# A change to a kernel

A Trainium2 kernel in raw Bass. Each change is traced through the code before it is run; then its result is given, and at the end why.

## The inputs

From the reference program:

~~~python
kernel_name = 'mk_vit_tower_d1_tok_img768_r4_3ce28e'
~~~

The reference program's inputs, by name, type and shape:

~~~text
x: float32 [64, 3, 64, 64]
L0_tok_gamma: float32 [3840]
L0_tok_beta: float32 [3840]
L0_tok_W: float32 [3840, 192]
L0_tok_b: float32 [192]
L0_attn_W_qkv: float32 [192, 576]
L0_attn_b_qkv: float32 [576]
L0_attn_W_proj: float32 [192, 192]
L0_attn_b_proj: float32 [192]
L0_attn_W_gp: float32 [192, 49]
L0_attn_alpha: float32 []
L0_ffn_v_w: float32 [192]
L0_ffn_v_b: float32 []
L0_ffn_gate_w: float32 [192, 8]
L0_ffn_gate_b: float32 [8]
L0_ffn_w1: float32 [8, 192, 768]
L0_ffn_b1: float32 [8, 768]
L0_ffn_w2: float32 [8, 768, 192]
L0_ffn_b2: float32 [8, 192]
L0_ffn_out_w: float32 [2, 192]
L0_ffn_out_b: float32 [192]
L0_ffn_bk_scale: float32 [192]
~~~

## The kernel

This version passes the check below. Parts that the changes do not touch are left out, as marked.

~~~python
from contextlib import ExitStack
import concourse.bass as bass
from concourse import mybir
F32 = mybir.dt.float32
F32R = mybir.dt.float32r
BF16 = mybir.dt.bfloat16
I32 = mybir.dt.int32
U32 = mybir.dt.uint32
ACT = mybir.ActivationFunctionType
ALU = mybir.AluOpType
AX = mybir.AxisListType
P = 128
IMAGES, PLACES, D = 64, 16, 192
TOKENS = IMAGES * PLACES
TILES = TOKENS // P
HALF = TILES // 2
SPLIT = 2
HT = HALF * P
LO = 128
HI = D - LO
SHIFTS = 5
FEATURES = 3840
CHUNKS = 8
INNER = 6
ORDER = (0, 6, 1, 7, 2, 3, 4, 5)
# ... lines 26 to 32 stand in the diff
VG = D + GROUPS
VGE = VG + VG % 2
E, F = 8, 768
FC = F // P
FH = F // 2
TOP = 2
BLOCKS = (TOP * TOKENS - E) // P + E
EVEN = BLOCKS + BLOCKS % 2
BCOLS = EVEN + 2
FAR = 2 * TOP * TOKENS
PAIRS = E // 2
BR = E
# ... lines 45 to 58 left out
C_PART = C_TILE + TOP * TILES
C_OFF = C_PART + 1
C_ALL = C_OFF + P
def tower(nc, pixels, mult_w, edge_w, gammas_betas, tok_b, wqkv, wpg, b_proj, alpha, gate, w1, bias1, w2, b2, spec_w, bk,
          consts, out):
    hn2_rows = nc.dram_tensor("hn2_rows", (TOKENS, D), F32, kind="Internal").ap()
    with ExitStack() as ctx:
# ... lines 66 to 69 left out
        bank = [ctx.enter_context(nc.psum_tensor(f"bank{i}", [P, 512], F32)) for i in range(5, 8)]
        psT = ctx.enter_context(nc.psum_tensor("psT", [P, 4, 512], F32))
        psE = ctx.enter_context(nc.psum_tensor("psE", [P, 512], F32))
        b0, b1, b2k, b3 = (psT[:, i, :] for i in range(4))
        b4 = psE[:, :]
        b5, b6, b7 = (t[:, :] for t in bank)
        cst = sb("cst", [P, C_ALL])
        sizes = [2 * TOKENS, TOKENS, 2 * D, CHUNKS * (D + 1), D, P, 840]
        with ExitStack() as lent:
            X = lent.enter_context(nc.sbuf_tensor("X", [P, CHUNKS, TOKENS], F32))
            early = lent.enter_context(nc.sbuf_tensor("early", [P, sum(sizes)], F32))
            tah, tal, tbb, tbh = (lent.enter_context(nc.sbuf_tensor(n, [P, TOKENS], F32R))
# ... lines 82 to 84 left out
        with ExitStack() as lent:
            gah, gal, gbb, gbl = (lent.enter_context(nc.sbuf_tensor(n, [P, VGE], F32R))
                                  for n in ("gah", "gal", "gbb", "gbl"))
# ... lines 88 to 93 stand in the diff
        sqsum = part[1]
        We = part[2].rearrange("p (a n) -> p a n", a=2)[0:EDGE]
        weff = part[3].rearrange("p (a n) -> p a n", a=CHUNKS)
        bacc = part[4]
        one = part[5]
        gb = sb("gb", [P, (2 * SHIFTS + 1) * CHUNKS])
        gam, bet = (gb[:, i * CHUNKS * SHIFTS:(i + 1) * CHUNKS * SHIFTS].rearrange("p (c s) -> p c s", c=CHUNKS)
                    for i in range(2))
        mult = gb[:, 2 * CHUNKS * SHIFTS:]
        tokb = sb("tokb", [P, D])
        g_sb = sb("g_sb", [P, D])
        bw_sb = sb("bw_sb", [P, D])
# ... lines 106 to 118 left out
        sd = sb("sd", [P, TILES])
        warm = sb("warm", [P, 1])
# ... lines 121 to 129 stand in the diff
        wpb = sb("wpb", [HI, VG])
        wvTa = sb("wvTa", [P, D + 1])
# ... lines 132 to 135 left out
        qk = sb("qk", [P, 4, TOKENS])
        q0, k0, q1, k1 = qk[:, 0], qk[:, 1], qk[0:HI, 2], qk[0:HI, 3]
        hg = qk[:, 0, 0:F]
        hT = qk[:, 1, 0:F].rearrange("p (c n) -> p c n", n=P)
# ... lines 140 to 147 left out
        Wt = attn[:, 0:INNER * SHIFTS * D].rearrange("p (a s n) -> p a s n", a=INNER, s=SHIFTS)
# ... lines 149 to 168 left out
        before = sb("before", [P, E * TILES])
# ... lines 170 to 177 left out
        JH, JB = TOP * TILES * P // 2, TOP * TILES * BCOLS
        ohoff = shared[:, 0:JH].bitcast(BF16).rearrange("p (r n) -> p r n", n=P)
# ... lines 180 to 183 left out
        wtab = shared[:, JH + JB:JH + JB + 3 * JB // 2].bitcast(BF16).rearrange("p (r a n) -> p r a n", a=3, n=BCOLS)
# ... lines 185 to 193 left out
        nblk = sb("nblk", [1, 4], I32)
# ... lines 195 to 213 left out
        ysb = (g_sb, bw_sb, *(hn[:, i, :] for i in range(4)))
        gate_ps = (b2k, b3)
        o_ps = ((b2k, b3), (b6, b5))
        vg = psT[:, 2:4, :].rearrange("p a (b n) -> p a b n", b=2)
        ident = cst[:, C_ID:C_ID + P]
        diag = cst[:, C_DIAG:C_DIAG + P]
        ones = cst[:, C_ONE:C_ONE + P]
# ... lines 221 to 227 stand in the diff
            a_ge pe_hgT v_hgT pe_y v_y d_scatter pe_base v_out v_gidx
            p_pass v_sq p_done d_lo p_b1 v_xl t_col p_clear a_q1 p_q1 a_g1 p_g1 a_t v_t v_cw
            p_cw pe_wtab v_wslot d_base p_tabr v_gid v_gwm a_vps a_g a_hi v_blk a_tabr a_top v_top a_hn
            v_nmr v_hnb v_var a_sd v_off pe_sc p_lo p_grow""".split()
        S = {n: sem(n) for n in names}
        d_x = [sem(f"d_x{c}") for c in range(CHUNKS)]
        d_wa = [sem(f"d_wa{i}") for i in range(PAIRS)]
        d_wb = [sem(f"d_wb{i}") for i in range(PAIRS)]
        d_w = [sem(f"d_w{c}") for c in range(CHUNKS)]
        block = ctx.enter_context(nc.Block())
        @block.sync
        def _(sp):
            sp.dma_start(gb[:, :], gammas_betas).then_inc(S["s_gb"], 16)
            for c in ORDER:
                k = CROWS[c]
                if c < INNER:
                    sp.dma_start(Wt[:, c, :, :], mult_w[c]).then_inc(d_w[c], 16)
                else:
                    sp.dma_start(We[:, c - INNER, :], edge_w[c - INNER]).then_inc(d_w[c], 16)
                sp.dma_start(X[0:k, c, :], pixels[c, 0:k, :]).then_inc(d_x[c], 16)
            sp.dma_start(cst[:, :], consts).then_inc(S["s_cst"], 16)
            sp.dma_start(tokb[:, :], tok_b.partition_broadcast(P)).then_inc(S["s_tokb"], 16)
            sp.dma_start(wqa[:, :], wqkv[0:LO]).then_inc(S["s_qkv"], 16)
            sp.dma_start(wqb[:, :], wqkv[LO:]).then_inc(S["s_qkv"], 16)
            sp.dma_start(wpa[:, :], wpg[0:LO]).then_inc(S["s_wp"], 16)
            sp.dma_start(wpb[:, :], wpg[LO:]).then_inc(S["s_wp"], 16)
            sp.dma_start(bpr[:, :], b_proj.partition_broadcast(P)).then_inc(S["s_bpr"], 16)
            sp.dma_start(sig[:, 0:1], alpha.partition_broadcast(P)).then_inc(S["s_alpha"], 16)
            sp.dma_start(wgate[:, :], gate[0:LO]).then_inc(S["s_gate"], 16)
            sp.dma_start(wgateb[:, :], gate[LO:]).then_inc(S["s_gate"], 16)
            sp.dma_start(last_w[0:E, :], b2).then_inc(S["s_sw"], 16)
# ... lines 259 to 265 stand in the diff
                for i in range(2):
                    sp.dma_start(w1p[i * HI:(i + 1) * HI, pair, BL, :],
                                 w1[pair, LO:D, :].rearrange("e p f -> p e f")).then_inc(d_wb[g], 16)
# ... lines 269 to 274 stand in the diff
            sp.wait_ge(S["pe_o"], 2)
            sp.wait_ge(S["p_hb"], 2)
            for e in range(E):
                sp.dma_start(w2s[:, e * FC:(e + 1) * FC, :],
                             w2[e].rearrange("(p c) d -> p c d", c=FC)).then_inc(S["s_w2"], 16)
            sp.wait_ge(S["p_ones"], 4)
            sp.wait_ge(S["v_feat"], 1)
            for r in range(2):
                sp.dma_start(rows_last[E + r:E + r + 1, :].rearrange("r (b n) -> r b n", n=PLACES),
                             z[:, r, :]).then_inc(S["d_feat"], 16)
            for f in range(2):
                sp.wait_ge(S["v_out"], 2 * f + 2)
                sp.dma_start(out[f * HT:(f + 1) * HT].rearrange("(t p) d -> p t d", p=P),
                             hb[:, half[f], :]).then_inc(S["d_base"], 16)
            sp.wait_ge(S["d_base"], 32)
        @block.gpsimd
        def _(pool):
            pool.memset(hnTb[HI:HI + 1, :], 1.0).then_inc(S["p_ones"], 1)
# ... lines 293 to 301 left out
            def low_parts(src_a, src_b, ah, al, bb, bl, high, done):
                pool.wait_ge(S[high], 4)
                pool.tensor_tensor(al, src_a, ah.bitcast(F32), ALU.subtract).then_inc(S[done], 1)
                pool.wait_ge(S[done], 1)
                pool.tensor_tensor(bl[0:HI], src_b[0:HI], bb[0:HI].bitcast(F32), ALU.subtract).then_inc(S[done], 1)
                pool.wait_ge(S[done], 2)
                pool.tensor_tensor(bl[96:97], src_b[HI:HI + 1], bl[HI:HI + 1].bitcast(F32),
                                   ALU.subtract).then_inc(S[done], 1)
                pool.wait_ge(S[done], 3)
            low_parts(wqa[:, 0:2 * D], wqb[:, 0:2 * D], qah[:, :], qal[:, :], qbb[:, :], qbl[:, :], "a_q1", "p_q1")
            def low_of_pair(g, low, rows):
# ... lines 313 to 323 stand in the diff
            for i, g in enumerate((gah, gal, gbb, gbl)):
                pool.memset(g[:, VG:VGE].bitcast(F32), 0.0).then_inc(S["p_clear"], 1)
# ... lines 326 to 330 left out
            pool.wait_ge(S["v_h"], 2)
            pool.wait_ge(S["v_hnb"], 2)
            for f in range(2):
                pool.tensor_tensor(hb[:, half[f], :], h[:, half[f], :],
                                   bpr[:, :].unsqueeze(1).broadcast_to([P, HALF, D]),
                                   ALU.add).then_inc(S["p_hb"], 1)
            pool.wait_ge(S["p_hb"], 2)
            for e in THIN_POOL:
# ... lines 339 to 344 stand in the diff
            low_of_pair(1, BL, HI)
            low_of_pair(2, BL, HI)
            for i, b in enumerate((b1h, b1l)):
                pool.dma_start(w1p[HI + i:HI + i + 1, :, BL, :], b.bitcast(F32)).then_inc(S["d_bias"], 16)
# ... lines 349 to 351 left out
            done = [0]
            def grown(ins):
                done[0] += 1
                ins.then_inc(S["p_grow"], 1)
                pool.wait_ge(S["p_grow"], done[0])
# ... lines 357 to 370 left out
            pool.tensor_tensor(tabr[:, :, 1, :], ohblk[:, :, :],
                               cst[:, C_TILE:C_TILE + TOP * TILES].unsqueeze(2).broadcast_to([P, TOP * TILES, BCOLS]),
                               ALU.mult).then_inc(S["p_tabr"], 1)
# ... lines 374 to 381 stand in the diff
            def gather(b, parity, index, copied):
                pool.wait_ge(S["pe_xT"], b - 1)
# ... lines 384 to 388 left out
            def scatter(b, index, rows, earlier):
# ... lines 390 to 394 left out
                pool.indirect_dma_start(out, bass.IndirectOffsetOnAxis(index, 0), rows[:, :], None,
                                        bounds_check=last_row, oob_is_err=False, compute_op=ALU.add
                                        ).then_inc(S["d_scatter"], 16)
# ... lines 398 to 403 stand in the diff
            pool.wait_ge(S["p_cw"], 1)
            pool.tensor_tensor(cwr[:, 0, :], weight, cwb[:, 0, :], ALU.subtract).then_inc(S["p_cw"], 1)
            pool.wait_ge(S["p_cw"], 2)
            pool.tensor_copy(cwb[:, 1, :], cwr[:, 0, :]).then_inc(S["p_cw"], 1)
            pool.wait_ge(S["p_cw"], 3)
            pool.tensor_tensor(cwr[:, 1, :], cwr[:, 0, :], cwb[:, 1, :], ALU.subtract).then_inc(S["p_cw"], 1)
            pool.wait_ge(S["p_cw"], 4)
# ... lines 411 to 416 stand in the diff
                                   ALU.mult).then_inc(S["p_cw"], 1)
                pool.wait_ge(S["p_cw"], 6 + i)
# ... lines 419 to 426 left out
            with pool.Fori(0, inner) as i:
# ... lines 428 to 431 left out
            gather(inner * 2 + 10, 0, cur[:, 0:1], inner * 2 + 1)
            for k in range(4):
                scatter(inner * 2 + 6 + k, cur[:, 2 + k % 2:3 + k % 2], ysb[k % 2], inner * 32 + 96 + 16 * k)
            pool.wait_ge(S["d_scatter"], inner * 32 + 160)
# ... lines 436 to 442 stand in the diff
                k = CROWS[c]
                act.activation(Xsq[0:k, i % 2, :], X[0:k, c, :], ACT.Square).then_inc(S["a_sq"], 1)
            def high_parts(src_a, src_b, ah, bb, bl, done):
                act.activation(ah, src_a, ACT.Copy).then_inc(S[done], 1)
                act.activation(bb[0:HI], src_b[0:HI], ACT.Copy).then_inc(S[done], 1)
                act.activation(bb[HI:P], src_b[0:HI], ACT.Copy).then_inc(S[done], 1)
                act.activation(bl[HI:HI + 1], src_b[HI:HI + 1], ACT.Copy).then_inc(S[done], 1)
# ... lines 450 to 459 stand in the diff
            def norm_rows(src, f):
                for t in range(f * HALF + SPLIT, (f + 1) * HALF):
                    act.activation(hn[:, t, :], src[:, t, :], ACT.Identity, bias=nmr[:, t:t + 1],
                                   scale=rstd[:, t:t + 1]).then_inc(S["a_hn"], 1)
# ... lines 464 to 472 left out
            act.activation(wvTa[:, :], b4[:, 0:D + 1], ACT.Copy).then_inc(S["a_wvT"], 1)
            act.activation(wvTb[:, :], b4[0:HI, 256:256 + D + 1], ACT.Copy).then_inc(S["a_wvT"], 1)
            def mixed_weights():
                act.wait_ge(S["pe_wg"], 1)
                act.activation(wga[:, :], b4[:, 0:VG], ACT.Copy).then_inc(S["a_wg"], 1)
                act.activation(wgb[:, :], b4[0:HI + 1, 256:256 + VG], ACT.Copy).then_inc(S["a_wg"], 1)
# ... lines 479 to 481 left out
            def high_rows(f, bank_a):
                act.wait_ge(S["pe_hT"], 2 * f + 1)
                act.activation(tah[:, cols[f]], bank_a, ACT.Copy).then_inc(S["a_t"], 1)
                act.wait_ge(S["pe_hT"], 2 * f + 2)
                act.activation(tbb[0:HI, cols[f]], b6[0:HI, :], ACT.Copy).then_inc(S["a_t"], 1)
                act.wait_ge(S["a_t"], 3 * f + 2)
                act.activation(tbh[0:HI, cols[f]], tbb[0:HI, cols[f]].bitcast(F32), ACT.Copy).then_inc(S["a_t"], 1)
# ... lines 489 to 498 left out
            act.wait_ge(S["v_h"], 2)
# ... lines 500 to 519 left out
            def share_values(f):
                act.wait_ge(S["a_vp"], f + 1)
                act.activation(vps[:, half[f], :], vp[:, half[f], :], ACT.Copy,
                               scale=sig[:, 3:4]).then_inc(S["a_vps"], 1)
# ... lines 524 to 526 left out
            def take_weights(f):
                act.wait_ge(S["pe_AT"], f + 1)
                act.activation(AT[:, half[f], :].rearrange("p t n -> p (t n)"), (b0, b1)[f],
                               ACT.Copy).then_inc(S["a_AT"], 1)
# ... lines 531 to 537 left out
            act.activation(sig[:, 1:2], sig[:, 0:1], ACT.Exp, scale=-1.0).then_inc(S["a_sig"], 1)
# ... lines 539 to 545 left out
            act.wait_ge(S["p_hb"], 2)
# ... lines 547 to 559 left out
            for f in range(2):
# ... lines 561 to 564 left out
                act.wait_ge(S["a_hn"], (f + 3) * (HALF - SPLIT))
                act.dma_start(hn2_rows[f * HT:(f + 1) * HT].rearrange("(t p) d -> p t d", p=P),
# ... lines 567 to 573 stand in the diff
            act.activation(slope[0:IMAGES, :], b4[0:IMAGES, 0:PLACES], ACT.Copy).then_inc(S["a_vT"], 1)
            act.activation(slope[IMAGES:P, ::-1], b4[0:IMAGES, 0:PLACES], ACT.Copy).then_inc(S["a_vT"], 1)
# ... lines 576 to 580 left out
            act.activation(tabr[:, :, 0, :], ohblk[:, :, :], ACT.Copy,
                           scale=cst[:, C_PART:C_PART + 1]).then_inc(S["a_tabr"], 1)
            for i in range(OFF_ACT):
                r = TOP * TILES - OFF_ACT + i
                act.activation(offsq[:, i, :], cst[:, C_OFF:C_OFF + P], ACT.Square, bias=slotf[:, r:r + 1],
                               scale=-1.0).then_inc(S["a_off"], 1)
            for i in range(OFF_ACT):
                r = TOP * TILES - OFF_ACT + i
                act.wait_ge(S["a_off"], OFF_ACT + i)
                act.activation(ohoff[:, r, :], offsq[:, i, :], ACT.Relu, bias=cst[:, C_ONE:C_ONE + 1],
                               scale=-1.0).then_inc(S["a_off"], 1)
            act.wait_ge(S["p_ones"], 4)
            for f in range(2):
                act.wait_ge(S["pe_combT"], f + 1)
                act.activation(rows_last[0:E, cols[f]], (b5, b6)[f][0:E, :], ACT.Copy).then_inc(S["a_combT"], 1)
            act.wait_ge(S["v_emap"], 1)
            n = act.value_load(nblk[0:1, 0:1], min_val=TOP * TOKENS // P, max_val=EVEN)
            def high_x(b):
                act.activation(xan[:, :], b7[:, 0:P], ACT.Copy, scale=-1.0).then_inc(S["a_xh"], 1)
                act.activation(xbb[0:HI, :], b7[0:HI, P:2 * P], ACT.Copy, scale=-1.0).then_inc(S["a_xh"], 1)
                act.wait_ge(S["a_xh"], b * 4 + 2)
                act.activation(xah[:, :], xan[:, :].bitcast(F32), ACT.Copy, scale=-1.0).then_inc(S["a_xh"], 1)
                act.activation(xbh[0:HI, :], xbb[0:HI, :].bitcast(F32), ACT.Copy, scale=-1.0).then_inc(S["a_xh"], 1)
# ... lines 604 to 626 left out
        def _(dve):
            count = [0]
            def link(ins):
                count[0] += 1
                ins.then_inc(S["v_chain"], 1)
                dve.wait_ge(S["v_chain"], count[0])
            dve.memset(one[:, :], 1.0).then_inc(S["v_one"], 1)
            link(dve.memset(sqsum[:, :], 0.0))
# ... lines 635 to 648 stand in the diff
                                         ALU.add).then_inc(S["v_acc"], 1)
            def sum_squares(i):
                k = CROWS[ORDER[i]]
                dve.wait_ge(S["a_sq"], i + 1)
                dve.wait_ge(S["v_sq"], i + 1)
                dve.scalar_tensor_tensor(sqsum[0:k], Xsq[0:k, i % 2, :], mult[0:k, ORDER[i]:ORDER[i] + 1], sqsum[0:k],
                                         ALU.mult, ALU.add).then_inc(S["v_sq"], 1)
            link(dve.memset(bacc[:, :], 0.0))
            made = added = 0
# ... lines 658 to 673 stand in the diff
                    sum_squares(n - 1)
            sum_squares(CHUNKS - 1)
            dve.wait_ge(S["s_cst"], 16)
            dve.tensor_copy(offb[:, :], cst[:, C_OFF:C_OFF + P]).then_inc(S["v_off"], 1)
# ... lines 678 to 683 stand in the diff
            link(dve.tensor_scalar(st[:, 0, :].rearrange("p (a b) -> p a b", b=2), tview[:, :, :, D], -1.0 / FEATURES,
                                   None, ALU.mult))
            link(dve.tensor_tensor(st[:, 1, :], st[:, 0, :], st[:, 0, :], ALU.mult))
            link(dve.scalar_tensor_tensor(st[:, 2, :], b4[:, 0:TILES], 1.0 / FEATURES, st[:, 1, :],
                                          ALU.mult, ALU.subtract))
            dve.tensor_scalar(st[:, 5, :], st[:, 2, :], EPS, None, ALU.add).then_inc(S["v_var"], 1)
# ... lines 690 to 698 stand in the diff
                                                   ALU.mult, ALU.add)
                link(ins)
                for t in range(f * HALF, (f + 1) * HALF):
                    ins = dve.scalar_tensor_tensor(h[:, t, :], tv[t][:, 0:D], st[:, 3, t:t + 1], ttmp[:, t, :],
                                                   ALU.mult, ALU.add)
# ... lines 704 to 710 stand in the diff
                for t in range(f * HALF, (f + 1) * HALF):
                    ins = dve.bn_stats(bn6[:, t, :], src[:, t, :])
                link(ins)
                for t in range(f * HALF, (f + 1) * HALF):
                    ins = dve.bn_aggr(mv[:, t, :], bn6[:, t, :])
                link(ins)
                dve.tensor_scalar(var[:, half[f]], mv[:, half[f], 1], EPS, None, ALU.add).then_inc(S["v_var"], 1)
                if between:
                    between()
# ... lines 720 to 724 left out
                for t in range(f * HALF, f * HALF + SPLIT):
                    ins = dve.tensor_scalar(hn[:, t, :], src[:, t, :], mv[:, t, 0:1], rstd[:, t:t + 1],
                                            ALU.subtract, ALU.mult)
                ins.then_inc(S["v_hnb"], 1)
            def low_rows(f, bank_a):
                dve.wait_ge(S["a_t"], 3 * f + 2)
                dve.tensor_tensor(tal[:, cols[f]], bank_a, tah[:, cols[f]].bitcast(F32), ALU.subtract)
                dve.tensor_tensor(tbb[HI:P, cols[f]], b6[0:HI, :], tbb[0:HI, cols[f]].bitcast(F32),
                                  ALU.subtract).then_inc(S["v_t"], 1)
# ... lines 734 to 738 left out
            def low_heads(f):
                dve.wait_ge(S["pe_qk"], 3 * f + 3)
                dve.tensor_copy(q1[:, cols[f]], b5[0:HI, :])
                dve.tensor_copy(k1[:, cols[f]], b5[HI:P, :]).then_inc(S["v_qk"], 1)
            def groups_less_max(f):
                dve.wait_ge(S["a_gelu"], f + 1)
                g = gw[:, half[f], :]
                link(dve.tensor_reduce(gred[:, 0, half[f]], g, AX.X, ALU.max))
                dve.tensor_tensor(g, g, gred[:, 0, half[f]].unsqueeze(2).broadcast_to([P, HALF, GROUPS]),
                                  ALU.subtract).then_inc(S["v_gsub"], 1)
# ... lines 749 to 805 left out
            for f in range(2):
                dve.wait_ge(S["pe_o"], f + 1)
                dve.wait_ge(S["p_hb"], f + 1)
                for i in range(2):
                    hv = hb[:, f * HALF + 2 * i:f * HALF + 2 * i + 2, :]
                    ins = dve.tensor_tensor(hv, o_ps[f][i].rearrange("p (b n) -> p b n", b=2)[:, :, 0:D], hv, ALU.add)
# ... lines 812 to 819 left out
            for t in range(TILES):
                ins = dve.max(m8[:, t, :], gv[:, t // HALF, t % HALF, 0:E])
# ... lines 822 to 827 left out
            for t in range(TILES):
                ins = dve.max_index(i8[:, t, :], m8[:, t, :], gv[:, t // HALF, t % HALF, 0:E])
            link(ins)
            for j in range(TOP):
                ins = dve.tensor_tensor(oh[:, j], i8[:, :, j].unsqueeze(2).broadcast_to([P, TILES, E]),
# ... lines 833 to 836 left out
            dve.tensor_tensor(lg[:, :, :].rearrange("p (f t) e -> p f t e", f=2), gv[:, :, :, 0:E],
                              by(m8[:, :, 0]).unsqueeze(3).broadcast_to([P, 2, HALF, E]),
                              ALU.subtract).then_inc(S["v_lsub"], 1)
            dve.tensor_tensor(best[:, :, :], m8[:, :, 0:TOP].rearrange("p t j -> p j t"),
                              m8[:, :, 0].unsqueeze(1).broadcast_to([P, TOP, TILES]),
                              ALU.subtract).then_inc(S["v_top"], 1)
# ... lines 843 to 855 left out
            link(dve.tensor_tensor(blk[:, 2, :], blk[:, 1, :], blk[:, 0, :], ALU.subtract))
            link(dve.scalar_tensor_tensor(slot[:, :, :], blk[:, 2, :].unsqueeze(2).broadcast_to([P, E, TILES]),
                                          float(P), rank[:, :, :], ALU.mult, ALU.add))
            for j in range(TOP):
                ins = dve.tensor_tensor(ohp[:, j], oh[:, j], slot[:, :, :].rearrange("p e t -> p t e"), ALU.mult)
            link(ins)
            with nc.allow_low_precision("whole numbers below 4096"):
                link(dve.tensor_reduce(sloti[:, 0, :], ohp[:, :, :, :].rearrange("p j t e -> p (j t) e"), AX.X,
                                       ALU.add))
            dve.tensor_scalar(sloti[:, 2, :], sloti[:, 0, :], -P, None, ALU.bitwise_and)
# ... lines 866 to 871 stand in the diff
            dve.sem_inc(S["v_blk"], 1)
            for r in range(JT - OFF_ACT):
                dve.tensor_scalar(ohoff[:, r, :], offb[:, :], slotf[:, r:r + 1], None,
                                  ALU.is_equal).then_inc(S["v_tabr"], 1)
            link(dve.tensor_tensor(emt[:, :, :],
                                   cst[0:1, C_BLK:C_BLK + BCOLS].unsqueeze(2).broadcast_to([1, BCOLS, E - 1]),
                                   blk[0:1, 1, 0:E - 1].unsqueeze(1).broadcast_to([1, BCOLS, E - 1]), ALU.is_ge))
            link(dve.tensor_scalar(nblk[:, 2:3], blk[0:1, 1, E - 1:E], 1.0, None, ALU.add))
            dve.tensor_reduce(emtf[:, :], emt[:, :, :], AX.X, ALU.add)
            link(dve.tensor_scalar(nblk[:, 0:1], nblk[:, 2:3], -2, None, ALU.bitwise_and))
# ... lines 882 to 889 left out
            dve.tensor_scalar(gid[:, :], gidr[:, :], TOKENS - 1, None, ALU.bitwise_and).then_inc(S["v_gid"], 1)
# ... lines 891 to 903 left out
            for j in range(TOP):
                ins = dve.tensor_tensor(combt[:, j], oh[:, j], cw[:, j, :].unsqueeze(2).broadcast_to([P, TILES, E]),
                                        ALU.mult)
            link(ins)
            dve.tensor_tensor(comb[:, :, :], combt[:, 0], combt[:, 1], ALU.add).then_inc(S["v_comb"], 1)
            dve.wait_ge(S["p_grow"], 3 + 2 * ON_POOL)
            def grow_chain(start, stop):
                for n in range(start, stop):
                    w = n + 1
# ... lines 913 to 919 stand in the diff
                link(dve.tensor_tensor(det[:, 0:2], top[:, PLACES:PLACES + 2], top[:, PLACES:PLACES + 2], ALU.mult))
                link(dve.tensor_tensor(det[:, 2:3], det[:, 0:1], det[:, 1:2], ALU.add))
                dve.tensor_tensor(prod[:, 0], ahead[:, PLACES:PLACES + 2, :],
                                  back[:, 0, :].unsqueeze(1).broadcast_to([IMAGES, 2, PLACES]), ALU.mult)
# ... lines 924 to 930 stand in the diff
                dve.scalar_tensor_tensor(z[:, 0, :], prod[:, 2, 1], det[:, 6:7], prod[:, 0, 0], ALU.mult, ALU.add)
                link(dve.scalar_tensor_tensor(z[:, 1, :], prod[:, 2, 0], det[:, 4:5], prod[:, 0, 1], ALU.mult, ALU.add))
                dve.tensor_scalar(z[:, :, :], z[:, :, :], -10.0, 10.0, ALU.max, ALU.min).then_inc(S["v_feat"], 1)
            def low_x(b):
                dve.wait_ge(S["a_xh"], b * 4 + 2)
                dve.scalar_tensor_tensor(xal[:, :], b7[:, 0:P], -1.0, xan[:, :].bitcast(F32), ALU.mult, ALU.subtract)
                dve.scalar_tensor_tensor(xbb[HI:P, :], b7[0:HI, P:2 * P], -1.0, xbb[0:HI, :].bitcast(F32), ALU.mult,
                                         ALU.subtract).then_inc(S["v_xl"], 1)
# ... lines 939 to 947 left out
            def take_y(b, parity, earlier):
# ... lines 949 to 951 left out
                dve.tensor_scalar(ysb[parity][:, :], b4[:, 0:D], wslot[:, 1, bass.ds(b, 1)], None,
# ... lines 953 to 955 left out
            def add_base(q):
                dve.wait_ge(S["pe_base"], q + 1)
                dve.tensor_tensor(hb[:, 2 * q:2 * q + 2, :],
                                  (b5, b6)[q % 2].rearrange("p (b n) -> p b n", b=2)[:, :, 0:D],
# ... lines 960 to 966 stand in the diff
            dve.sem_inc(S["v_wslot"], 1)
            link(dve.tensor_tensor(wslot[:, 0, :], wparts[:, 1, :], wparts[:, 2, :], ALU.add))
            link(dve.tensor_tensor(wslot[:, 1, :], wparts[:, 0, :], wslot[:, 0, :], ALU.add))
            for b in range(6):
                take_h(b)
                low_x(b + 2)
# ... lines 973 to 991 left out
        def _(pe):
# ... lines 993 to 995 left out
            def idle_work(bank, times):
                for _ in range(times):
                    pe.matmul(bank.rearrange("p (a n) -> p a n", n=P), offb[:, :],
                              offb[:, :].unsqueeze(1).broadcast_to([P, 4, P]), start=True, stop=True)
            pe.wait_ge(S["v_one"], 1)
            for i in range(WARM):
                pe.matmul(b7[:, 0:P], one, one, start=True, stop=True)
# ... lines 1003 to 1010 stand in the diff
                for j in range(ON_DVE, SHIFTS if c < INNER else 0):
                    pe.matmul(b6[:, 0:D], bet[0:k, c, j:j + 1].broadcast_to([k, P]), Wt[:, c, j, :],
                              start=(i == 0 and j == ON_DVE), stop=False, skip_group_check=True)
                pe.wait_ge(d_x[c], 16)
                for t in range(TILES):
# ... lines 1016 to 1022 stand in the diff
            mm.then_inc(S["t_sum"], 1)
# ... lines 1024 to 1027 left out
            idle_work(b7, 3)
            pe.wait_ge(S["v_var"], 1)
            pe.transpose(b4[:, 0:LO], wqa[:, V:V + LO], ident)
            pe.transpose(b4[:, LO:D + 1], wqb[:, V:V + LO], ident[0:HI + 1, 0:HI + 1])
            pe.transpose(b4[0:HI, 256:256 + LO], wqa[:, V + LO:V + D], ident)
# ... lines 1033 to 1039 left out
            pe.matmul(b4[0:HI + 1, 256:256 + VG], wvTa[:, LO:D + 1], wpa[:, :], start=True, stop=False,
                      skip_group_check=True)
            pe.matmul(b4[0:HI + 1, 256:256 + VG], wvTb[:, LO:D + 1], wpb[:, :], start=False, stop=True,
                      skip_group_check=True).then_inc(S["pe_wg"], 1)
            pe.wait_ge(S["p_ones"], 2)
            def turn_rows(f, n, low, turned):
                pe.wait_ge(S["v_hnb"], n)
                pe.wait_ge(S["a_hn"], n * (HALF - SPLIT))
                for t in range(HALF):
                    mm = pe.transpose((b7, b4)[f][:, tok(t)], hn[:, f * HALF + t, 0:LO], ident)
                mm.then_inc(S[turned], 1)
# ... lines 1051 to 1057 stand in the diff
            for f in range(2):
                for i, dst in enumerate((b0, b1, b5)):
                    part = slice(i * LO, (i + 1) * LO)
                    if f > 0:
                        if i < 2:
                            pe.wait_ge(S["a_q"], i + 1)
                        else:
                            pe.wait_ge(S["v_qk"], f)
# ... lines 1066 to 1073 left out
                    pe.matmul(dst, qbb[:, part], tbb[:, cols[f]], start=False, stop=True).then_inc(S["pe_qk"], 1)
# ... lines 1075 to 1077 left out
                pe.wait_ge(S["v_h"], 2)
                if f > 0:
                    pe.wait_ge(S["a_vp"], f)
                pe.wait_ge(S["p_g1"], 3)
                for t in range(HALF):
                    dst = vg[:, t // 2, t % 2, 0:VGE]
                    T = f * HALF + t
# ... lines 1085 to 1088 left out
                    mm = pe.matmul(dst, tbh[0:97, tok(T)], gbl[0:97, :], start=False, stop=True)
                mm.then_inc(S["pe_vg"], 1)
            def turn_groups(f):
                pe.wait_ge(S["v_gw"], f + 1)
                pe.wait_ge(S["a_q"], f + 3)
                for t in range(HALF):
                    mm = pe.transpose((b0, b1)[f][0:GROUPS, tok(t)], gw[:, f * HALF + t, :], ident)
                mm.then_inc(S["pe_gwT"], 1)
            def scores(f, tiles):
                pe.wait_ge(S["a_q"], 2 * f + 2)
                pe.wait_ge(S["v_qk"], f + 1)
                for t in tiles:
                    T = f * HALF + t
                    dst = (b7, b4)[f][:, tok(t)]
                    pe.matmul(dst, q0[:, tok(T)], k0[:, tok(T)], start=True, stop=False)
                    mm = pe.matmul(dst, q1[:, tok(T)], k1[:, tok(T)], start=False, stop=True)
                return mm
            def group_products(f):
                pe.wait_ge(S["a_gwT"], f + 1)
                for t in range(HALF):
                    T = f * HALF + t
                    mm = pe.matmul((b6, b5)[f][:, tok(t)], gwT[:, tok(T)], gwT[:, tok(T)], start=True, stop=True)
# ... lines 1111 to 1113 left out
            def turn_weights(f):
                pe.wait_ge(S["v_A"], f + 1)
                for t in range(HALF):
                    mm = pe.transpose((b0, b1)[f][:, tok(t)], Aw[:, f * HALF + t, :], ident)
                mm.then_inc(S["pe_AT"], 1)
            def shared_values(f):
# ... lines 1120 to 1122 left out
                for T in range(f * HALF, (f + 1) * HALF):
                    pe.matmul(attended(T), gwm[:, T, :], vps[:, T, :], start=(T % 2 == 0), stop=False,
                              skip_group_check=True)
            def scored_values(f):
                pe.wait_ge(S["a_AT"], f + 1)
                for T in range(f * HALF, (f + 1) * HALF):
                    mm = pe.matmul(attended(T), AT[:, T, :], vp[:, T, :], start=False, stop=True,
                                   skip_group_check=True)
                mm.then_inc(S["pe_o"], 1)
# ... lines 1132 to 1144 left out
            def gate_logits(tiles):
                for T in tiles:
                    t, dst = T % HALF, gate_ps[T // HALF]
                    pe.matmul(dst[:, t * 16:t * 16 + E + 1], hnTa[:, tok(T)], wgate[:, :], start=True, stop=False)
                    mm = pe.matmul(dst[:, t * 16:t * 16 + E + 1], hnTb[:, tok(T)], wgateb[:, :], start=False,
# ... lines 1150 to 1153 left out
            idle_work(b1, 5)
            pe.wait_ge(S["a_hT"], 1)
            pe.wait_ge(S["v_hT"], 1)
            gate_logits(range(3))
            turn_rows(1, 4, b1, "pe_h2T")
            gate_logits(range(3, HALF)).then_inc(S["pe_gate"], 1)
            pe.wait_ge(S["a_hT"], 2)
            pe.wait_ge(S["v_hT"], 2)
            gate_logits(range(HALF, TILES)).then_inc(S["pe_gate"], 1)
# ... lines 1163 to 1169 stand in the diff
            pe.matmul(b5[:, 256:256 + E * TILES], cst[:, C_TRI:C_TRI + P], mo, start=True,
                      stop=True).then_inc(S["pe_rank"], 1)
            idle_work(b1, 10)
            pe.wait_ge(S["a_tabr"], 1)
            pe.wait_ge(S["p_tabr"], 1)
            JT = TOP * TILES
            for r in range(JT):
                if r < JT - OFF_ACT:
                    pe.wait_ge(S["v_tabr"], r + 1)
                else:
                    pe.wait_ge(S["a_off"], r - JT + 2 * OFF_ACT + 1)
                mm = pe.matmul(b2k[:, 0:2 * BCOLS], ohoff[:, r, :], tabr[:, r, :, :].rearrange("p a b -> p (a b)"),
                               start=(r == 0), stop=(r == JT - 1))
            mm.then_inc(S["pe_tab"], 1)
            idle_work(b1, 8)
            pe.wait_ge(S["v_comb"], 1)
            for f in range(2):
                for t in range(HALF):
                    mm = pe.transpose((b5, b6)[f][0:E, tok(t)], comb[:, f * HALF + t, :], ident)
                mm.then_inc(S["pe_combT"], 1)
# ... lines 1190 to 1192 left out
            pe.wait_ge(S["d_bias"], 32)
# ... lines 1194 to 1200 left out
            def turn_x(rows):
                pe.transpose(b7[:, 0:P], rows[:, 0:LO], ident)
                pe.transpose(b7[0:HI, P:2 * P], rows[:, LO:D], ident).then_inc(S["pe_xT"], 1)
            def up(part, e, b):
                dst = (b0, b1)[part][:, 0:FH]
# ... lines 1206 to 1211 left out
                if part == 0:
                    pe.wait_ge(S["v_xl"], b + 1)
                pe.matmul(dst, xal[:, :], piece(AH), start=False, stop=False)
                pe.matmul(dst, xbb[:, :], piece(BH), start=False, stop=True).then_inc(S[f"pe_up{part}"], 1)
            def turn_h():
                for c in range(FC):
                    part = c // 3
                    mm = pe.transpose((b2k, b3)[part][:, (c % 3) * P:(c % 3 + 1) * P], hg[:, c * P:(c + 1) * P],
                                      ident)
                    if c % 3 == 2:
                        mm.then_inc(S["pe_hgT"], 1)
            def down(e):
                for c in range(FC):
                    mm = pe.matmul(b4[:, 0:D], hT[:, c, :], w2s[:, bass.ds(e * FC + c, 1), :], start=(c == 0),
                                   stop=(c == FC - 1))
                mm.then_inc(S["pe_y"], 1)
# ... lines 1228 to 1230 left out
            pe.wait_ge(S["a_xh"], 4)
            up(0, first, 0)
# ... lines 1233 to 1243 stand in the diff
                                   start=True, stop=True)
                mm.then_inc(S["pe_base"], 1)
            e_down = pe.snap(last_expert, min_val=0, max_val=E - 1)
# ... lines 1247 to 1250 left out
            pe.wait_ge(S["a_ge"], 2)
            turn_h()
# ... lines 1253 to 1258 stand in the diff
            for q in range(TILES // 2):
                if q >= 2:
# ... lines 1261 to 1266 left out
            half_n = pe.value_load(nblk[0:1, 2:3], min_val=TOP * TOKENS // P // 2, max_val=EVEN // 2)
# ... lines 1268 to 1315 left out
def lay_pixels(x):
# ... lines 1317 to 1321 left out
    inner = padded[:, :, 1:65, 1:65]
# ... lines 1323 to 1382 left out
~~~

## The check

Each version is built for the chip and then run in the instruction-level simulator with its race detector on. The run must end, and the outputs must be finite and agree with the reference within bounds. A version can fail by a data race, a semaphore race, a deadlock, NaN or inf, wrong values, a read of memory that it has not written, or a refusal by the build. The simulator fills memory that was never written with NaN and refuses most reads of bytes that still belong to an earlier tile. The race detector takes semaphore waits and drains, with what follows from them, as order. Queue order serves between TensorE's matmuls and transposes, except in the row-tile case below; on another engine it does not order a compute instruction's write after an earlier compute instruction's read, whatever the distance. It also counts as data races, when nothing orders them, two engines on one PSUM bank and 32-partition quadrant, reads included; two matmuls from different row tiles of one tiling mode into one bank and quadrant; and two Pool instructions in which different Q7 cores both read or both write the same 16 partitions, the cores being counted from each operand's start partition. A wait on an engine's compute instruction covers its earlier compute instructions. Most reads of SBUF or PSUM bytes last written under another tensor's name are refused, padding included.

## Change 1, to the kernel above

~~~diff
--- before.py
+++ after.py
@@ -26,7 +26,7 @@
 ON_DVE = 4
 WARM = 18
 ON_POOL, AT_FIRST = 9, 6
-OFF_ACT = 4
+OFF_ACT = 3
 EDGE = 96
 CROWS = [P] * INNER + [EDGE] * 2
 GROUPS = 49
@@ -88,6 +88,9 @@
         shared = sb("shared", [P, TOP * TILES * (P // 2 + BCOLS + 3 * BCOLS // 2)])
         w1p = sb("w1p", [P, E, 4, F])
         w1r = w1p.bitcast(F32R)
+        b1r = shared[0:BR, 4 * VGE:4 * VGE + F]
+        b1h = shared[0:BR, 0:F].bitcast(F32R)
+        b1l = shared[32:32 + BR, 0:F].bitcast(F32R)
         starts = [sum(sizes[:i]) for i in range(len(sizes) + 1)]
         part = [early[:, starts[i]:starts[i + 1]] for i in range(len(sizes))]
         Xsq = part[0].rearrange("p (a n) -> p a n", a=2)
@@ -121,9 +124,6 @@
         nmr = sb("nmr", [P, TILES])
         hnTa = sb("hnTa", [P, TOKENS])
         hnTb = sb("hnTb", [HI + 1, TOKENS])
-        b1r = hnTa[0:BR, 0:F]
-        b1h = hnTb[0:BR, 0:F].bitcast(F32R)
-        b1l = hnTa[32:32 + BR, 0:F].bitcast(F32R)
         wqa = spot[5]
         wqb = sb("wqb", [HI + 1, 3 * D])
         wpa = sb("wpa", [P, VG])
@@ -221,7 +221,7 @@
         half = [slice(0, HALF), slice(HALF, TILES)]
         cols = [slice(0, HT), slice(HT, TOKENS)]
         names = """s_cst s_gb s_tokb s_qkv s_wp s_bpr s_alpha s_gate s_sw d_b1 d_bias s_w2 s_bk v_weff a_sq
-            v_chain v_one v_acc t_sum v_h p_hb pe_hT a_hT pe_qk a_q v_qk pe_vg a_vp a_gelu v_gsub
+            v_chain v_one v_acc t_sum t_beta a_w v_h p_hb pe_hT a_hT pe_qk a_q v_qk pe_vg a_vp a_gelu v_gsub
             a_gexp v_gw pe_gwT a_gwT pe_wvT a_wvT pe_wg a_wg pe_gw v_csub a_cexp v_A pe_AT a_AT pe_o d_hn2
             pe_h2T v_hT pe_gate v_v pe_vT a_vT a_off v_clip v_lsub a_lexp v_M pe_rank v_tabr pe_tab v_tab v_emap
             p_ones a_sig v_sig v_comb pe_combT v_feat d_feat v_sw a_combT d_xg0 d_xg1 pe_xT a_xh pe_up0 pe_up1
@@ -259,7 +259,6 @@
             sp.dma_start(last_w[E:E + 3, :], spec_w).then_inc(S["s_sw"], 16)
             sp.wait_ge(S["p_ones"], 3)
             sp.dma_start(scales[E:E + 3, :], bk.partition_broadcast(3)).then_inc(S["s_bk"], 16)
-            sp.dma_start(b1r, bias1).then_inc(S["d_b1"], 16)
             def first_weights(g):
                 pair = slice(2 * g, 2 * g + 2)
                 sp.dma_start(w1p[:, pair, AL, :], w1[pair, 0:LO, :].rearrange("e p f -> p e f")).then_inc(d_wa[g], 16)
@@ -269,6 +268,7 @@
             first_weights(3)
             sp.wait_ge(S["t_sum"], 1)
             first_weights(0)
+            sp.dma_start(b1r, bias1).then_inc(S["d_b1"], 16)
             first_weights(1)
             sp.wait_ge(S["pe_vg"], 2)
             first_weights(2)
@@ -313,11 +313,6 @@
                 pool.wait_ge(S["a_hi"], HIGHS.index((2 * g + 1, low)) + 1)
                 pool.dma_start(w1p[0:rows, 2 * g:2 * g + 2, low, :], w1p[0:rows, 2 * g:2 * g + 2, low - 1, :],
                                accum_op=ALU.add).then_inc(S["d_lo"], 16)
-            pool.wait_ge(S["d_b1"], 16)
-            pool.tensor_copy(b1h, b1r).then_inc(S["p_b1"], 1)
-            pool.wait_ge(S["p_b1"], 1)
-            pool.tensor_tensor(b1l, b1r, b1h.bitcast(F32), ALU.subtract).then_inc(S["p_b1"], 1)
-            pool.wait_ge(S["p_b1"], 2)
             pool.wait_ge(S["t_sum"], 1)
             pool.memset(gbl[HI:P, :].bitcast(F32), 0.0).then_inc(S["p_clear"], 1)
             pool.wait_ge(S["p_clear"], 3)
@@ -339,6 +334,12 @@
                 pool.wait_ge(S["a_hi"], HIGHS.index((e, BL)) + 1)
                 pool.tensor_tensor(w1p[0:HI, e, BL, :], w1p[0:HI, e, BL, :], w1p[0:HI, e, BH, :],
                                    ALU.add).then_inc(S["p_lo"], 1)
+            pool.wait_ge(S["d_b1"], 16)
+            pool.wait_ge(S["pe_vg"], 2)
+            pool.tensor_copy(b1h, b1r).then_inc(S["p_b1"], 1)
+            pool.wait_ge(S["p_b1"], 1)
+            pool.tensor_tensor(b1l, b1r, b1h.bitcast(F32), ALU.subtract).then_inc(S["p_b1"], 1)
+            pool.wait_ge(S["p_b1"], 2)
             pool.wait_ge(d_wb[2], 32)
             pool.wait_ge(S["p_lo"], len(THIN_POOL))
             low_of_pair(1, AL, P)
@@ -374,8 +375,6 @@
             grow_chain(AT_FIRST, ON_POOL)
             pool.wait_ge(S["v_emap"], 1)
             pool.wait_ge(S["d_hn2"], 32)
-            inner = pool.value_load(nblk[0:1, 1:2], min_val=TOP * TOKENS // P // 2 - 5, max_val=EVEN // 2 - 5)
-            last_row = pool.to_reg(TOKENS - 1)
             def gather_rows(rows, index, landed):
                 pool.indirect_dma_start(rows[:, :], None, hn2_rows,
                                         bass.IndirectOffsetOnAxis(index, 0)).then_inc(landed, 16)
@@ -398,6 +397,8 @@
             pool.wait_ge(S["v_gid"], 1)
             for b in range(2):
                 gather_rows(xg[b], gid[:, b:b + 1], S[f"d_xg{b}"])
+            inner = pool.value_load(nblk[0:1, 1:2], min_val=TOP * TOKENS // P // 2 - 5, max_val=EVEN // 2 - 5)
+            last_row = pool.to_reg(TOKENS - 1)
             pool.wait_ge(S["v_cw"], 1)
             weight = cw[:, :, :].rearrange("p j t -> p (j t)")
             pool.tensor_copy(cwb[:, 0, :], weight).then_inc(S["p_cw"], 1)
@@ -411,6 +412,7 @@
             pool.tensor_copy(cwb[:, 2, :], cwr[:, 1, :]).then_inc(S["p_cw"], 1)
             pool.wait_ge(S["p_cw"], 5)
             pool.wait_ge(S["pe_tab"], 1)
+            pool.wait_ge(S["v_xl"], 1)
             for i in range(3):
                 pool.tensor_tensor(wtab[:, :, i, :], ohblk[:, :, :],
                                    cwb[:, i, :].unsqueeze(2).broadcast_to([P, TOP * TILES, BCOLS]),
@@ -436,7 +438,19 @@
             pool.sem_inc(S["p_done"], 1)
         @block.scalar
         def _(act):
+            def first_product(c):
+                act.wait_ge(S["s_gb"], 16)
+                act.wait_ge(d_w[c], 16)
+                if c < INNER:
+                    ins = act.activation(weff[:, c, 0:D], Wt[:, c, 0, :], ACT.Copy, scale=gam[:, c, 0:1])
+                else:
+                    ins = act.activation(weff[0:EDGE, c, 0:D], We[:, c - INNER, :], ACT.Copy,
+                                         scale=gam[0:EDGE, c, 0:1])
+                ins.then_inc(S["a_w"], 1)
+            first_product(ORDER[0])
             for i, c in enumerate(ORDER):
+                if i + 1 < CHUNKS:
+                    first_product(ORDER[i + 1])
                 act.wait_ge(d_x[c], 16)
                 if i >= 2:
                     act.wait_ge(S["v_sq"], i)
@@ -450,10 +464,10 @@
             act.wait_ge(S["s_qkv"], 32)
             act.wait_ge(S["p_clear"], 2)
             high_parts(wqa[:, 0:2 * D], wqb[:, 0:2 * D], qah[:, :], qbb[:, :], qbl[:, :], "a_q1")
+            act.wait_ge(S["t_col"], 1)
+            act.activation(g_sb[:, :], b5[:, 0:D], ACT.Copy).then_inc(S["a_g"], 1)
             act.wait_ge(S["v_var"], 1)
             act.activation(st[:, 6, :], st[:, 5, :], ACT.Sqrt).then_inc(S["a_sd"], 1)
-            act.wait_ge(S["t_col"], 1)
-            act.activation(g_sb[:, :], b5[:, 0:D], ACT.Copy).then_inc(S["a_g"], 1)
             def deviation(f, turn):
                 act.wait_ge(S["v_var"], turn)
                 act.activation(sd[:, half[f]], var[:, half[f]], ACT.Sqrt).then_inc(S["a_sd"], 1)
@@ -567,7 +581,6 @@
                               hn[:, half[f], :]).then_inc(S["d_hn2"], 16)
                 if f == 0:
                     high_w1(15, 16)
-                    act.wait_ge(S["d_bias"], 32)
                 act.wait_ge(S["pe_h2T"], 2 * f + 1)
                 act.activation(hnTa[:, cols[f]], (b7, b4)[f], ACT.Copy).then_inc(S["a_hT"], 1)
             act.wait_ge(S["pe_vT"], 1)
@@ -635,14 +648,14 @@
             dve.sem_inc(S["v_sq"], 1)
             dve.wait_ge(S["s_gb"], 16)
             dve.tensor_copy(weff[:, :, D:D + 1], mult.unsqueeze(2))
-            def effective(c, i, done):
+            def effective(n, c, i, done):
                 dst = weff[:, c, 0:D]
-                if i == 0:
-                    ins = dve.tensor_scalar(dst, Wt[:, c, 0, :], gam[:, c, 0:1], None, ALU.mult)
+                if i == 1:
+                    dve.wait_ge(S["a_w"], n + 1)
                 else:
                     dve.wait_ge(S["v_weff"], done)
-                    ins = dve.scalar_tensor_tensor(dst, Wt[:, c, i, :], gam[:, c, i:i + 1], dst, ALU.mult, ALU.add)
-                ins.then_inc(S["v_weff"], 1)
+                dve.scalar_tensor_tensor(dst, Wt[:, c, i, :], gam[:, c, i:i + 1], dst, ALU.mult, ALU.add
+                                         ).then_inc(S["v_weff"], 1)
             def shifted(rows, k, c, i, done):
                 dve.wait_ge(S["v_acc"], done)
                 dve.scalar_tensor_tensor(bacc[0:k], rows, bet[0:k, c, i:i + 1], bacc[0:k], ALU.mult,
@@ -658,16 +671,16 @@
             for n, c in enumerate(ORDER):
                 dve.wait_ge(d_w[c], 16)
                 if c < INNER:
-                    for i in range(SHIFTS):
-                        effective(c, i, made)
+                    for i in range(1, SHIFTS):
+                        effective(n, c, i, made)
                         made += 1
-                        if i < ON_DVE:
-                            shifted(Wt[:, c, i, :], P, c, i, added)
+                        if n > 0:
+                            shifted(Wt[:, c, i - 1, :], P, c, i - 1, added)
                             added += 1
+                    for i in range(ON_DVE if n == 0 else 0):
+                        shifted(Wt[:, c, i, :], P, c, i, added)
+                        added += 1
                 else:
-                    dve.tensor_scalar(weff[0:EDGE, c, 0:D], We[:, c - INNER, :], gam[0:EDGE, c, 0:1], None,
-                                      ALU.mult).then_inc(S["v_weff"], 1)
-                    made += 1
                     shifted(We[:, c - INNER, :], EDGE, c, 0, added)
                     added += 1
                 if n > 0:
@@ -678,6 +691,9 @@
             dve.wait_ge(S["s_sw"], 32)
             dve.wait_ge(S["s_bk"], 16)
             dve.tensor_tensor(last_w[:, :], last_w[:, :], scales[:, :], ALU.mult).then_inc(S["v_sw"], 1)
+            dve.wait_ge(S["t_beta"], 1)
+            dve.wait_ge(S["s_tokb"], 16)
+            link(dve.tensor_tensor(bw_sb[:, :], b6[:, 0:D], tokb[:, :], ALU.add))
             dve.wait_ge(S["t_sum"], 1)
             tview = psT[:, :, :].rearrange("p a (b n) -> p a b n", b=2)
             tv = [tview[:, t // 2, t % 2, :] for t in range(TILES)]
@@ -690,9 +706,7 @@
             dve.wait_ge(S["a_sd"], 1)
             link(dve.reciprocal(st[:, 3, :], st[:, 6, :]))
             link(dve.tensor_tensor(st[:, 4, :], st[:, 0, :], st[:, 3, :], ALU.mult))
-            dve.wait_ge(S["s_tokb"], 16)
             dve.wait_ge(S["a_g"], 1)
-            link(dve.tensor_tensor(bw_sb[:, :], b6[:, 0:D], tokb[:, :], ALU.add))
             def make_h(f):
                 for t in range(f * HALF, (f + 1) * HALF):
                     ins = dve.scalar_tensor_tensor(ttmp[:, t, :], g_sb[:, :], st[:, 4, t:t + 1], bw_sb[:, :],
@@ -704,7 +718,6 @@
                 ins.then_inc(S["v_h"], 1)
                 dve.wait_ge(S["v_h"], f + 1)
             def take_low_rows(f, bank):
-                dve.wait_ge(S["d_bias"], 32)
                 dve.wait_ge(S["pe_h2T"], 2 * f + 2)
                 dve.tensor_copy(hnTb[0:HI, cols[f]], bank[0:HI, :]).then_inc(S["v_hT"], 1)
             def norm(src, f, turn, between=None):
@@ -866,6 +879,7 @@
             link(dve.tensor_scalar(sloti[:, 1, :], sloti[:, 0, :], P - 1, None, ALU.bitwise_and))
             dve.tensor_copy(slotf[:, :], sloti[:, 1, :])
             JT = TOP * TILES
+            dve.wait_ge(S["d_bias"], 32)
             link(dve.tensor_tensor(ohblk[:, :, :], sloti[:, 2, :].unsqueeze(2).broadcast_to([P, JT, BCOLS]),
                                    cst[:, C_BLK128:C_BLK128 + BCOLS].unsqueeze(1).broadcast_to([P, JT, BCOLS]),
                                    ALU.is_equal))
@@ -913,7 +927,7 @@
                     link(dve.tensor_tensor(step[:, w:], grow[:, n, w:], grow[:, n + 1, w:], ALU.add))
                     link(dve.scalar_tensor_tensor(grow[:, n + 2, w:], grow[:, n + 1, w - 1:WIDE - 1],
                                                   slope[:, n:n + 1], step[:, w:], ALU.mult, ALU.add))
-            def features(between):
+            def features():
                 top = grow[0:IMAGES, PLACES + 1, :]
                 ahead = grow[0:IMAGES, 1:PLACES + 1, :].rearrange("p n w -> p w n")
                 dve.tensor_copy(back[:, :, :], grow[IMAGES:P, PLACES:0:-1, PLACES:PLACES + 2].rearrange("p n w -> p w n"))
@@ -924,7 +938,6 @@
                 dve.tensor_tensor(prod[:, 1], ahead[:, PLACES - 1:PLACES + 1, :],
                                   back[:, 1, :].unsqueeze(1).broadcast_to([IMAGES, 2, PLACES]), ALU.mult)
                 link(dve.reciprocal(det[:, 3:4], det[:, 2:3]))
-                between()
                 dve.tensor_tensor(prod[:, 2], prod[:, 0], prod[:, 1], ALU.add)
                 link(dve.tensor_scalar(det[:, 4:7], top[:, PLACES:PLACES + 3], det[:, 3:4], None, ALU.mult))
                 link(dve.tensor_scalar(prod[:, 0], prod[:, 2], det[:, 5:6], None, ALU.mult))
@@ -960,7 +973,8 @@
                                   hb[:, 2 * q:2 * q + 2, :], ALU.add).then_inc(S["v_out"], 1)
             grow_chain(ON_POOL, PLACES)
             low_x(0)
-            features(lambda: low_x(1))
+            features()
+            low_x(1)
             middle = dve.value_load(nblk[0:1, 3:4], min_val=TOP * TOKENS // P // 2 - 4, max_val=EVEN // 2 - 4)
             dve.wait_ge(S["pe_wtab"], 1)
             link(dve.tensor_copy(wparts[:, :, :].rearrange("p a b -> p (a b)"), b4[:, 0:3 * BCOLS]))
@@ -1003,8 +1017,11 @@
             made = 0
             for i, c in enumerate(ORDER):
                 k = CROWS[c]
-                made += SHIFTS if c < INNER else 1
-                pe.wait_ge(S["v_weff"], made)
+                if c < INNER:
+                    made += SHIFTS - 1
+                    pe.wait_ge(S["v_weff"], made)
+                else:
+                    pe.wait_ge(S["a_w"], i + 1)
                 mm = pe.matmul(b5[:, 0:D], one[0:k], weff[0:k, c, 0:D], start=(i == 0), stop=(i == CHUNKS - 1))
                 if i == CHUNKS - 1:
                     mm.then_inc(S["t_col"], 1)
@@ -1016,7 +1033,8 @@
                     pe.matmul(tview[:, t // 2, t % 2, 0:D + 1], X[0:k, c, tok(t)], weff[0:k, c, :],
                               start=(i == 0 and t % 2 == 0), stop=(i == CHUNKS - 1), skip_group_check=True)
             pe.wait_ge(S["v_acc"], 2 + INNER * ON_DVE)
-            pe.matmul(b6[:, 0:D], one, bacc[:, :], start=False, stop=True, skip_group_check=True)
+            pe.matmul(b6[:, 0:D], one, bacc[:, :], start=False, stop=True,
+                      skip_group_check=True).then_inc(S["t_beta"], 1)
             pe.wait_ge(S["v_sq"], CHUNKS + 1)
             for t in range(TILES):
                 mm = pe.matmul(b4[:, t:t + 1], sqsum[:, tok(t)], one[:, 0:1], start=True, stop=True)
@@ -1051,7 +1069,7 @@
                 for t in range(HALF):
                     mm = pe.transpose(low[0:HI, tok(t)], hn[:, f * HALF + t, LO:D], ident)
                 mm.then_inc(S[turned], 1)
-            idle_work(b7, 8)
+            idle_work(b7, 2)
             turn_rows(0, 1, b6, "pe_hT")
             pe.wait_ge(S["a_g"], 1)
             idle_work(b5, 2)
@@ -1163,7 +1181,7 @@
             pe.wait_ge(S["v_v"], 1)
             pe.matmul(b4[0:IMAGES, 0:PLACES], vx[:, :, :].rearrange("p t i -> p (t i)"), places[:, :], start=True,
                       stop=True).then_inc(S["pe_vT"], 1)
-            idle_work(b1, 7)
+            idle_work(b1, 4)
             pe.wait_ge(S["v_M"], 1)
             mo = M[:, :, :].rearrange("p t e -> p e t")
             pe.matmul(b5[:, 0:E * TILES], ones, mo, start=True, stop=True)
@@ -1233,11 +1251,6 @@
             up(1, first, 0)
             pe.wait_ge(S["d_xg1"], 16)
             turn_x(xg[1])
-            pe.wait_ge(S["p_cw"], 8)
-            for r in range(JT):
-                mm = pe.matmul(b4[:, 0:3 * BCOLS], ohoff[:, r, :], wtab[:, r, :, :].rearrange("p a b -> p (a b)"),
-                               start=(r == 0), stop=(r == JT - 1))
-            mm.then_inc(S["pe_wtab"], 1)
             def base(q):
                 for i in range(2):
                     mm = pe.matmul((b5, b6)[q % 2][:, i * 256:i * 256 + D], rows_last[:, tok(2 * q + i)], last_w[:, :],
@@ -1253,6 +1266,11 @@
             up(1, e_up, 1)
             pe.wait_ge(S["d_xg0"], 32)
             turn_x(xg[0])
+            pe.wait_ge(S["p_cw"], 8)
+            for r in range(JT):
+                mm = pe.matmul(b4[:, 0:3 * BCOLS], ohoff[:, r, :], wtab[:, r, :, :].rearrange("p a b -> p (a b)"),
+                               start=(r == 0), stop=(r == JT - 1))
+            mm.then_inc(S["pe_wtab"], 1)
             pe.wait_ge(S["a_combT"], 2)
             pe.wait_ge(S["v_sw"], 1)
             pe.wait_ge(S["d_feat"], 32)
~~~

### Trace

1. Hunks in order.
- OFF_ACT goes from 4 to 3.
- b1r, b1h and b1l leave hnTa/hnTb for `shared` (words 4*VGE.., 0.., and 0.. at partition 32).
- Semaphores t_beta and a_w are added.
- SP: the b1r DMA moves after t_sum and first_weights(0).
- Pool: the bias split moves after THIN_POOL with a new pe_vg wait; value_load and to_reg move; a v_xl wait comes before wtab.
- ACT: first_product writes weff; g_sb is read from b5 earlier; the d_bias wait goes.
- DVE: the weff chain starts at shift 1; bw_sb is made earlier after t_beta; d_bias moves to before ohblk; low_x(1) follows features.
- PE: new wait counts, t_beta, fewer idle matmuls, wtab product into b4 later.

2. Sizes. BLOCKS = 2040//128+8 = 23, EVEN = 24, BCOLS = 26. `shared` has 16*(64+26+39) = 2064 words. VG = 241, VGE = 242, 4*VGE = 968. b1r is words 968..1735, inside. b1h and b1l are words 0..767.

3. What else lives there? X and early are lent, then gah..gbl, then `shared` and w1p. From one base, X is words 0..8191 and early ends at 14352; `shared` plus w1p pairs 0 and 1 also end at 2064+12288 = 14352, which fits the waits in first_weights. So b1r lies over X. Its DMA follows `sp.wait_ge(S["t_sum"], 1)`. t_sum comes after all X matmuls on PE and after `pe.wait_ge(S["v_sq"], CHUNKS + 1)`, which covers ACT's squares. X is free.

4. Does b1r meet gah..gbl? These hold 4*242 = 968 words if packed, and b1r begins exactly at 968. If the allocator rounded each 968-byte row up to 992 bytes, gbl would be words 744..985 and would meet b1r on partitions 0..7, unordered. No printed line shows the rounding of `nc.sbuf_tensor`; this stays a residual risk.

5. b1h and b1l overwrite gah, gal, gbb and part of gbl. PE reads those last in the vg products; `pool.wait_ge(S["pe_vg"], 2)` precedes both writes. Pool does not newly hang there: it next waits d_wb[2], whose DMA SP issues only after pe_vg 2. The reads of b1r follow d_b1 16, under the same name `shared`.

6. Pool cores. b1l starts at partition 32 while its inputs start at 0. The `p_b1` 1 wait before it covers the THIN_POOL instructions, and the `p_b1` 2 wait follows it, so core differences are ordered.

7. Later owners of `shared` include ohoff words 0..1023 and wtab 1440..2063. DVE waits d_bias 32 before ohblk, then does sem_inc v_blk. Both ACT and Pool read ohblk to make tabr, so their order follows ohblk's completion (the waits themselves are partly left out). ACT's ohoff writes come after its tabr. The bias DMAs reading b1h/b1l are therefore finished. The removed d_bias waits guarded hnTa/hnTb, which no longer hold bias bytes. PE keeps its own d_bias wait before the experts.

8. weff counts. ACT gives a_w = 1 for c=0, 2 for c=6, 3 for c=1, 8 for c=5. DVE at n=0: i=1 waits a_w 1; i=2,3,4 wait v_weff 1,2,3; the total is 4. n=1 is an edge and adds none. n=2 waits a_w 3 and ends at 8. n=7 waits a_w 8 and ends at 24. PE waits 4, then a_w 2, then 8, up to 24. Column D comes from DVE's tensor_copy, covered for the edge at i=1 by PE's earlier v_weff 4 wait.

9. bacc: n=0 makes four shifts after the products, later interiors pair i-1 = 0..3, edges one each: 24+2 = 26 = 2 + INNER*ON_DVE. Each waits for v_acc of its predecessor.

10. Could ACT and DVE block each other? DVE n=7 needs a_w 8, issued at ACT i=6 before its own v_sq wait. ACT i=5 needs v_sq 5, which is sum_squares(3), done at DVE n=4. No cycle. The scale operands are [P,1] or [96,1] fp32 slices of gb after s_gb 16, legal for ScalarE.

11. Early PSUM reads. ACT reads b5 after t_col; PE's next printed b5 write is idle_work(b5, 2) behind a_g 1. DVE reads b6 after t_beta, the last matmul of that group; PE's next b6 write, turn_rows, waits v_hnb 1, later in DVE order than the linked bw_sb. Banks b5 and b6 differ, so no same-bank pair arises.

12. OFF_ACT = 3: DVE makes 13 rows, v_tabr 1..13. ACT makes three squares and three Relus, a_off 6. PE at r=13 waits 13-16+6+1 = 4; at r=15, 6. ACT waits 3, 4, 5. Consistent.

13. The new v_xl wait on Pool: v_xl 1 needs low_x(0), which needs a_xh 2, pe_xT 1 and d_xg0 16; Pool issued those gathers already. DVE's grow wait is met by Pool's chain before v_emap. No cycle. p_cw still reaches 5+3 = 8. inner and last_row are made before their printed uses.

14. The wtab product moves past a_ge 2, turn_h, block 1's up and `d_xg0` 32. Does b4 hold something live? down needs hT, copied only after turn_h, and the lines after turn_h are up(1), a wait and turn_x, so no down precedes it. DVE sits at pe_wtab before take_h(0); PE needs from DVE only v_xl 2, given by low_x(1) ahead of that wait. The third gather comes from Pool, whose printed wait is pe_xT b-1 = 1. Its other wait is left out; the gather after the loop uses v_gidx-like count inner*2+1, so the early gathers plausibly need none. DVE's wparts read follows pe_wtab; PE's guard before down is left out.

15. features: `link(dve.reciprocal...)` still covers prod[:, 0] and prod[:, 1] before prod[:, 2]. low_x(1) overwrites xal after a_xh 6, which follows turn_x(xg[1]), which follows both ups of block 0.

16. No certain fault appears. The riskiest new access is the b1r DMA at word 968 beside gbl; its release from X is closed by the t_sum wait, while its distance from gbl rests on packed allocation. Second is the later wtab product and its gather. A pass is forecast; a data race on b1r/gbl is the main alternative.

Verdict before the run: it passes the check (chance of passing: 72 in 100).

### Result

The version failed with a data race.

~~~text
RaceCondition: Single-core race (core 0)
WRITE(shared) without proper synchronization with prior op WRITE(gbl) which is Pool instruction #18, but this WRITE is only synchronized with Pool instructions through #7. The current op is SDMA packets on HWDGE queue of SP (qSPDynamicHW) engines 0,1,2,3,4,5,6,7 (#36 on engine 0).
Prior Instruction I-145 :  PL Memset wait:S[p_clear]>=6 out=[dt.float32@gbl_set+241:[[242, 128], [1, 1]]] mode=Const constant=0  update:S[p_clear]++1
Current Instruction I-90 :  SP DMACopy out=[dt.float32@shared_set+968:[[2064, 8], [1, 768]]] in=[dt.float32@in_bias1_dram_set:[[768, 8], [1, 768]]] queue=qSPDynamicHW mode=Copy oob_is_err=True cce_op=AluOpType.bypass single_packet=False ant_dge_precooked=True  update:S[d_b1]+=16
~~~

## Trying a fix

Step 4 names this fault: the SP write at `shared` word 968 meets Pool's `S[p_clear]>=6` memset of `gbl` column 241, as a 992-byte row stride would give. A repair can move `b1r` past padded `gbl`; moving only the source keeps the early load.

~~~diff
--- before.py
+++ after.py
@@ -89,5 +89,5 @@
         w1p = sb("w1p", [P, E, 4, F])
         w1r = w1p.bitcast(F32R)
-        b1r = shared[0:BR, 4 * VGE:4 * VGE + F]
+        b1r = shared[0:BR, 10 * P:10 * P + F]
         b1h = shared[0:BR, 0:F].bitcast(F32R)
         b1l = shared[32:32 + BR, 0:F].bitcast(F32R)
~~~

Word 1280 lies beyond four padded rows of about 248 words, and 1280 + 768 = 2048 stays within 2064. The range still lies over X, freed by `t_sum`; Pool's `p_b1` waits and DVE's `d_bias` wait precede the later tables there. No count changes. The remaining risk is a second fault that this race hid, most likely around the later `wtab` product in `b4`. Chance of passing: 84 in 100.

The patched version passed the check.

The run confirms that `b1r` at word 1280 no longer meets `gbl`, and that the rest of the change passes with it; it was not run on a chip. It does not settle the row unit, since 992 and 1024 bytes both fit. The patch cures the fault by moving the bytes, adds no wait, and gives up no overlap and no part of the change. That the tables over words 1280 to 2047 are written only after the bias has been split rests partly on waits of ACT and Pool that are left out above; the passing run supports it.

## Why change 1 failed

The rule is the checker's: unordered writes to the same bytes are a data race. Before the change `b1r` lay in `hnTa`, outside the lent bytes, so the bias DMA needed no order against `gbl`.

The code, with the overlap that the message shows, settles a chip too. PE reads `gbl` up to `pe_vg` 2, and Pool reads `b1r` only after that. A DMA landing amid this damages either `gbl`'s real columns or the bias, whichever is written first.

The trace in hindsight. Step 4 left this as "a residual risk", and step 16 forecast a pass although "its distance from gbl rests on packed allocation". Packing was assumed without support. The printed code showed the warning: `4 * VGE` leaves no spare word, `VGE` gives a 968-byte row that 32 does not divide, and no printed wait orders the bias DMA against Pool's `gbl` writes after the `t_sum` that both queues wait on. With zero margin, rounding the row up to a multiple of 32 bytes already makes the two meet, so it deserved more weight than a side remark.

Step 5's "part of gbl" also depends on the rounding: `b1h` and `b1l` end at word 767, which meets `gbl` if it starts at 744 but not if it starts at 768. Step 14 argued from a "v_gidx-like count" that the early gathers "plausibly need none"; that was a guess, though the patched version passed with the same order there. The recounted totals of 2064 and 14352 words and the semaphore counts hold.

To carry over. When a view is placed in a later tensor at an offset computed as the sum of earlier lent tensors' sizes, round each row up before adding, and treat a start exactly at the unrounded sum as an overlap until the rounding is excluded. Such an overlap is a race only where nothing orders the accesses.
